# A change to a kernel

A Trainium2 kernel in raw Bass. Each change is traced through the code before it is run; then its result is given, and at the end why.

## The inputs

The reference program's inputs, by name, type and shape:

~~~text
x: float32 [32, 128, 128]
ctx_1024: float32 [32, 128, 128]
mask_BxS2_if1: int32 [32, 128]
mask_BxS2_ik1: int32 [32, 128]
L0_xattn_W0: float32 [128, 128]
L0_xattn_W1: float32 [128, 128]
L0_ffn_router_w: float32 [8, 128]
L0_ffn_w1: float32 [8, 512, 128]
L0_ffn_b1: float32 [8, 512]
L0_ffn_w2: float32 [8, 128, 512]
L0_ffn_b2: float32 [8, 128]
L1_xattn_Wq: float32 [128, 128]
L1_xattn_bq: float32 [128]
L1_xattn_Wk: float32 [128, 128]
L1_xattn_bk: float32 [128]
L1_xattn_Wv: float32 [128, 128]
L1_xattn_bv: float32 [128]
L1_xattn_Wp: float32 [128, 128]
L1_xattn_bp: float32 [128]
L1_ffn_router_w: float32 [8, 128]
L1_ffn_router_b: float32 [8]
L1_ffn_W: float32 [8, 128, 256]
L1_ffn_V: float32 [8, 128, 256]
L1_ffn_W_out: float32 [8, 256, 128]
L2_xattn_ln1_w: float32 [128]
L2_xattn_ln1_b: float32 [128]
L2_xattn_ln2_w: float32 [128]
L2_xattn_ln2_b: float32 [128]
L2_xattn_Wq: float32 [128, 1024]
L2_xattn_Wkv: float32 [128, 2048]
L2_xattn_Wo: float32 [1024, 128]
L2_ffn_gate_w: float32 [128, 8]
L2_ffn_gate_up_w: float32 [8, 128, 512]
L2_ffn_down_w: float32 [8, 256, 128]
L3_xattn_Wq_w: float32 [128, 128]
L3_xattn_Wq_b: float32 [128]
L3_xattn_Wk_w: float32 [128, 128]
L3_xattn_Wk_b: float32 [128]
L3_ffn_gate_w: float32 [128, 8]
L3_ffn_w1: float32 [8, 128, 512]
L3_ffn_b1: float32 [8, 512]
L3_ffn_w2: float32 [8, 512, 128]
L3_ffn_b2: float32 [8, 128]
~~~

## The kernel

This version passes the check below. Parts that the changes do not touch are left out, as marked.

~~~python
from contextlib import ExitStack
import concourse.bass as bass
from concourse import mybir
import numpy as np
ALU = mybir.AluOpType
ACT = mybir.ActivationFunctionType
AX = mybir.AxisListType
F32 = mybir.dt.float32
BF16 = mybir.dt.bfloat16
I32 = mybir.dt.int32
U32 = mybir.dt.uint32
F32R = mybir.dt.float32r
F16 = mybir.dt.float16
P = 128
# ... lines 15 to 44 left out
        self.counter, self.seen = counter, 0
# ... lines 46 to 53 left out
        self.counter.value = self.base + turns * len(self.names)
# ... lines 55 to 61 left out
        self.sem, self.value = sem, 0
def weave(bodies):
    bodies = list(bodies)
    while bodies:
        bodies = [b for b in bodies if next(b, "end") != "end"]
class Stream:
    def __init__(self, counters, pe=(), act=(), dve=(), pool=()):
        self.pe, self.act, self.dve, self.pool = counters
        self.PE, self.ACT, self.DVE, self.POOL = (Steps(c, n) for c, n in zip(counters, (pe, act, dve, pool)))
    def close(self, turns):
        for steps in (self.PE, self.ACT, self.DVE, self.POOL):
            steps.close(turns)
def build(nc, A, out):
    with ExitStack() as top:
        names = set()
        def sb_in(ctx, name, shape, dt=F32):
            while name in names:
                name += "_"
            names.add(name)
            return ctx.enter_context(nc.sbuf_tensor(name, shape, dt))
        def sb(name, shape, dt=F32):
            return sb_in(top, name, shape, dt)
        def counter(name):
            return Counter(top.enter_context(nc.semaphore(name)))
        ps = top.enter_context(nc.psum_tensor("psum_banks", [P, 8, 512], F32))
        bank = [ps[:, i, :] for i in range(8)]
        X = sb("x_rows", [P, B, P])
        PAIRED = sb("paired_rows", [P, 2 * B * P])
        XN = PAIRED[:, 0:B * P].rearrange("p (t d) -> p t d", d=P)
        Y1 = PAIRED[:, B * P:2 * B * P].rearrange("p (t d) -> p t d", d=P)
        YY = PAIRED[:, :].rearrange("p (t k d) -> p t k d", k=2, d=P)
        CT = sb("ctx_rows", [P, B, P])
        CTT = sb("ctx_turned", [P, B, P])
        SETA1 = sb("expert_w1_a", [P, E * HB])
        SETA2 = sb("expert_w2_a", [P, E * H1])
        SETB = sb("expert_w_b", [P, E * HB + E * H1])
        SETB1, SETB2 = SETB[:, 0:E * HB], SETB[:, E * HB:E * HB + E * H1]
        ident = sb("ident", [P, P])
        tri = sb("tri", [P, P], BF16)
        ones = sb("ones", [P, P], BF16)
        iota8 = sb("iota8", [P, E])
        blocks = sb("head_blocks", [P, P + 16])
        wsmall = sb("wsmall", [P, 8, P])
        router = sb("router", [P, 4, E])
        rows3 = sb("bias_rows", [3, 4 * P + P], BF16)
        late_b1 = sb("expert_b1_late", [P, E * H1 // P])
        cols = sb("bias_cols", [P, 6])
        MX = sb("top_logits", [P, B, E])
        IX = sb("top_experts", [P, B, E])
        LG = sb("logits", [P, B, E])
        POS = sb("slots", [P, 2, B], U32)
        SOURCE = sb("source_rows", [P, TILES_TOP2], U32)
        DEST = sb("pair_rows", [P, TILES_TOP2], U32)
        WT = sb("mix_weights", [P, 2, B])
        tile_expert = sb("tile_expert", [1, TILES_TOP2], I32)
        iota_tile = sb("iota_tile", [P, TILES_TOP2])
        row_number = sb("row_number", [P, B])
        spare_row = sb("spare_row", [P, TILES_TOP2])
        ctx_mv = sb("ctx_mean_var", [P, B, 2])
        ctx_rstd = sb("ctx_rstd", [P, B])
        mask = sb("mask_row", [1, B * P], BF16)
        xn = nc.dram_tensor("normed_rows_dram", [B * P, P], F32).ap()
        ys = nc.dram_tensor("expert_rows", [2 * B * P + TILES_TOP2 * P, P], F32).ap()
        bias_dram = nc.dram_tensor("bias_split", [3, BIAS_TOTAL], BF16).ap()
        mask_dram = nc.dram_tensor("mask_rows", [2, B * P], BF16).ap()
        loaded = counter("loaded")
        split_raw = counter("split_raw")
        masks_loaded = counter("masks_loaded")
        W = 4
        TURNS = NG // W
        x_loaded = [counter(f"x_loaded{w}") for w in range(W)]
        ctx_loaded = [counter(f"ctx_loaded{w}") for w in range(W)]
        first_weights = counter("first_weights")
        mask_words = counter("mask_words")
        mask_made = counter("mask_made")
        mask_row = counter("mask_row")
        bias_split_made = counter("bias_split_made")
        masks_split_made = counter("masks_split_made")
        stream_counters = [[counter(f"{n}{w}") for n in ("pe_step", "act_step", "dve_step", "pool_step")] for w in range(W)]
        ctx_copied = [counter(f"ctx_copied{w}") for w in range(W)]
        pe_done = counter("pe_done")
        act_done = counter("act_done")
# ... lines 144 to 150 stand in the diff
        tiles_marked = counter("tiles_marked")
        iotas_made = counter("iotas_made")
        pairs_summed = counter("pairs_summed")
        gathered = [counter("gathered_even"), counter("gathered_odd")]
        rows_here = counter("rows_here")
        pairs_here = [counter(f"pairs_here{w}") for w in range(W)]
        sorted_in = [counter(f"sorted_in{i}") for i in range(SLOTS)]
        tile_stored = [counter(f"tile_stored{i}") for i in range(SLOTS)]
        tile_scattered = [counter(f"tile_scattered{i}") for i in range(SLOTS)]
        rows_turned = counter("rows_turned")
        hidden_made = counter("hidden_made")
        expert_made = counter("expert_made")
        rows_turned_kept = counter("rows_turned_kept")
        gates_kept = counter("gates_kept")
        weights_placed = counter("weights_placed")
        b2_loaded = counter("b2_loaded")
        hidden_kept = counter("hidden_kept")
        expert_kept = counter("expert_kept")
        combined = counter("combined")
        stored = counter("stored")
        weights_a = counter("weights_a")
        weights_b = counter("weights_b")
        weights_x = counter("weights_x")
        probs_scaled = counter("probs_scaled")
        pairs_staged = counter("pairs_staged")
        pairs_combined = counter("pairs_combined")
        latents_normed = counter("latents_normed")
        context_normed = counter("context_normed")
        latents_turned = counter("latents_turned")
        context_turned = counter("context_turned")
        turned_kept = counter("turned_kept")
        scales_made = counter("scales_made")
        tail_ready = counter("tail_ready")
        tail_stored = counter("tail_stored")
        tail_turned_made = counter("tail_turned_made")
        tail_kept = counter("tail_kept")
        logits_made = counter("logits_made")
        logits_read = counter("logits_read")
        y_turned = counter("y_turned")
        y_hi = counter("y_hi")
        y_kept = counter("y_kept")
        y_added = counter("y_added")
        def group(t, g):
            return t[:, bass.ds(g * G, G), :]
        def flat(ap):
            return ap.rearrange("p a d -> p (a d)")
        wraw = Y1[:, 0:6, :]
        b1raw = flat(Y1[0:2 * E * H1 // P, 6:7, :])
        NBC = BIAS_TOTAL // P
        braw = sb("bias_raw", [P, NBC])
        mask_i = flat(XN[0:B, 0:1, :]).bitcast(I32)
        mask_b = flat(XN[0:B, 1:2, :]).bitcast(BF16)[:, 0:P]
        def group_rows(name, i, w):
            at = (i * W + w) * G
            return A[name][at:at + G].rearrange("t p d -> p t d")
        with ExitStack() as ph:
            block = ph.enter_context(nc.Block())
            @block.sync
            def _(sp):
                sp.dma_start(mask_i, A["mask_BxS2_if1"]).then_inc(mask_words.sem, 16)
                for w in range(W):
                    sp.dma_start(group(X, w), group_rows("x", 0, w)).then_inc(x_loaded[w].sem, 16)
                sp.wait_ge(mask_made.sem, 1)
                sp.dma_start(mask[:, :].rearrange("a (b s) -> a b s", b=B), mask_b).then_inc(mask_row.sem, 16)
                sp.dma_start(router[:, 0, :], A["L0_ffn_router_w"].rearrange("e h -> h e"), allow_slow_non_contiguous=True).then_inc(first_weights.sem, 16)
            @block.gpsimd
            def _(pool):
                for c in stream_counters:
                    pool.drain().then_inc(c[3].sem, 1)
                pool.memset(ident[:, :], 0.0).then_inc(pool_done.sem, 1)
                pool.wait_ge(pool_done.sem, 1)
                pool.affine_select(out=ident[:, :], in_=ident[:, :], compare_op=ALU.not_equal, fill=1.0, base=0,
                                   pattern=[[-1, P]], channel_multiplier=1)
                pool.memset(blocks[:, :], 1.0)
                pool.memset(tri[:, :], 1.0)
                pool.iota(iota8[:, :], [[1, E]], base=0, channel_multiplier=0, allow_small_or_imprecise_dtypes=True)
                pool.iota(iota_tile[:, :], [[1, TILES_TOP2]], base=0, channel_multiplier=0, allow_small_or_imprecise_dtypes=True)
                pool.iota(spare_row[:, :], [[P, TILES_TOP2]], base=2 * B * P, channel_multiplier=1, allow_small_or_imprecise_dtypes=True)
                pool.iota(row_number[:, :], [[P, B]], base=0, channel_multiplier=1, allow_small_or_imprecise_dtypes=True).then_inc(pool_done.sem, 1)
                pool.wait_ge(pool_done.sem, 2)
# ... lines 231 to 323 left out
        def stay_awake(pe, w, bank_, products):
            if w == 0:
                for _ in range(products):
                    pe.matmul(bank_[:, :], ones[:, :], ones[:, :].unsqueeze(1).to_broadcast([P, 4, P]), start=True, stop=True)
# ... lines 328 to 371 left out
            return lambda j: flat(X[:, bass.ds(g * G + j, 1), :])
        def tile_in(t):
            return lambda j: t[:, j, :]
        TAIL = dict(pe=["turn_tail", "logits"], act=["tail_turned", "tail_kept"], dve=["tail_normed", "logits_kept"])
        def norm_tiles(ph):
            return {"stats": sb_in(ph, "norm_stats", [P, W * G, 6]), "mv": sb_in(ph, "mean_var", [P, W * G, 2]),
                    "rstd": sb_in(ph, "rstd", [P, W * G]), "work": sb_in(ph, "newton", [P, 3, W * G])}
        def tail_tiles(ph, rows, turned, w):
            return {"rows": rows, "stream": w, "turned": turned, "mx": sb_in(ph, "tail_max", [P, G, E]),
                    "ix": sb_in(ph, "tail_index", [P, G, E], U32), "lg": sb_in(ph, "tail_logits", [P, G, E])}
        def tail_norms(dve, ch, i, SS, st, T, free=None):
            norm_all(dve, ch, st, lambda w: x_tile(i * W + w), lambda w: tile_in(T[w]["tl"]["rows"]),
                     lambda w, ins: ins.then_inc(SS[w].dve.sem, SS[w].DVE.tick("tail_normed")), free)
        def tail_dve(dve, ch, g, i, S, tl, logits_bank):
            dve.wait_ge(S.pe.sem, S.PE.at(i, "logits"))
            ch.link(dve.tensor_copy(flat(tl["lg"][:, :, :]), logits_bank[:, 0:G * E]))
            for j in range(G):
                ins = dve.max(tl["mx"][:, j, :], tl["lg"][:, j, :])
            ch.link(ins)
            for j in range(G):
                ins = dve.max_index(tl["ix"][:, j, :], tl["mx"][:, j, :], tl["lg"][:, j, :])
            dve.tensor_copy(flat(group(MX, g)), flat(tl["mx"][:, :, :]))
            dve.tensor_copy(flat(group(LG, g)), flat(tl["lg"][:, :, :]))
            ch.link()
            dve.tensor_copy(flat(group(IX, g)), flat(tl["ix"][:, :, :])).then_inc(S.dve.sem, S.DVE.tick("logits_kept"))
            yield
        def tail_pe(pe, i, S, tl, layer, turn_bank, logits_bank):
            stay_awake(pe, tl["stream"], turn_bank, TAIL_PRODUCTS)
            pe.wait_ge(S.dve.sem, S.DVE.at(i, "tail_normed"))
            for j in range(G):
                ins = pe.transpose(turn_bank[:, j * P:(j + 1) * P], tl["rows"][:, j, :], ident[:, :])
            ins.then_inc(S.pe.sem, S.PE.tick("turn_tail"))
            yield
            pe.wait_ge(S.act.sem, S.ACT.at(i, "tail_turned"))
            if layer == 1:
                for j in range(G):
                    pe.matmul(logits_bank[:, j * E:(j + 1) * E], ones[0:3, :], rows3[:, R_ROUTER:R_ROUTER + E],
                              start=(j == 0), stop=False, skip_group_check=True)
            for j in range(G):
                ins = pe.matmul(logits_bank[:, j * E:(j + 1) * E], tl["turned"][:, j, :], router[:, layer, :],
                                start=(layer != 1 and j == 0), stop=True, skip_group_check=True)
            ins.then_inc(S.pe.sem, S.PE.tick("logits"))
            yield
        def tail_act(act, g, i, S, tl, turn_bank):
            act.wait_ge(S.pe.sem, S.PE.at(i, "turn_tail"))
            act.copy(flat(tl["turned"][:, :, :]), turn_bank[:, :]).then_inc(S.act.sem, S.ACT.tick("tail_turned"))
            yield
            act.copy(flat(group(XN, g)), flat(tl["rows"][:, :, :])).then_inc(S.act.sem, S.ACT.tick("tail_kept"))
            yield
        def turn_before(steps, i):
            return i * len(steps.names) + steps.base
        def streams(pe=(), act=(), dve=(), pool=(), tail=True):
            t = TAIL if tail else {}
            return [Stream(c, list(pe) + t.get("pe", []), list(act) + t.get("act", []), list(dve) + t.get("dve", []),
                           list(pool) + t.get("pool", [])) for c in stream_counters]
        def carve(big, at, shape):
            n = int(np.prod(shape[1:]))
            v = big[:, at:at + n]
            return v.rearrange("p (a b) -> p a b", b=shape[2]) if len(shape) == 3 else v
        def turn_group(pe, bank_, src):
            for j in range(G):
                ins = pe.transpose(bank_[:, j * P:(j + 1) * P], src(j), ident[:, :])
            return ins
        def attention_0():
            with ExitStack() as ph:
                SS = streams(pe=["turn_ctx", "keys"] + [f"{n}{h}" for h in range(2) for n in ("turn_u", "scores", "turn_p", "mixed")],
                             act=["ctx_turned", "keys_kept"] + [f"{n}{h}" for h in range(2) for n in ("u_turned", "exp", "p_turned")],
                             dve=["u_normed", "max0", "u_new", "max1"], pool=["x_and_u"])
                T = []
                for w in range(W):
                    t = {"keys": carve(SETA1, w * 2 * G * P, [P, 2, G * P]), "cg": carve(SETA2, w * 2 * G * P, [P, G, P]),
                         "probsT": carve(SETA2, (2 * w + 1) * G * P, [P, G, P]), "u": sb_in(ph, "u_rows", [P, G, P]),
                         "uT": sb_in(ph, "u_turned", [P, G, P]), "probs": sb_in(ph, "probs", [P, G, P]),
                         "xu": sb_in(ph, "x_plus_u", [P, G, P]),
                         "sums": sb_in(ph, "sums", [P, 2, G]), "nmax": sb_in(ph, "neg_max", [P, 2, G]), "rinv": sb_in(ph, "rinv", [P, 2, G]),
                         "A": bank[2 * w], "B": bank[2 * w + 1]}
                    t["tl"] = tail_tiles(ph, t["u"], t["uT"], w)
                    T.append(t)
                st = norm_tiles(ph)
                bres = sb_in(ph, "bias_rest", [P, 2, NBC])
# ... lines 452 to 457 stand in the diff
                    load_the_rest(sp, bsp, mbf, mraw)
                @block.gpsimd
                def _(pool):
                    def copy_ctx(w, i, S, t):
                        pool.wait_ge(ctx_loaded[w].sem, i * 16 + 16)
                        pool.tensor_copy(flat(t["cg"]), flat(group(CT, i * W + w))).then_inc(ctx_copied[w].sem, 1)
                    def body(w, i, S, t, more):
                        g = i * W + w
                        if more:
                            pool.wait_ge(S.pe.sem, S.PE.at(i, "turn_ctx"))
                            copy_ctx(w, i + 1, S, t)
                        yield
                        pool.wait_ge(S.dve.sem, S.DVE.at(i, "u_new"))
                        pool.tensor_tensor(flat(t["xu"][:, :, :]), flat(t["u"][:, :, :]), flat(group(X, g)), ALU.add).then_inc(S.pool.sem, S.POOL.tick("x_and_u"))
                        yield
                    for w in range(W):
                        copy_ctx(w, 0, SS[w], T[w])
                    pool.wait_ge(split_raw.sem, split_raw.value)
                    pool.tensor_scalar(mbf[:, 1, :], mraw[:, 1, :], 0.0, MASKED, ALU.is_equal, ALU.mult).then_inc(masks_split_made.sem, 1)
                    pool.tensor_copy(bsp[:, 0, :], braw[:, :]).then_inc(bias_split_made.sem, 1)
                    pool.drain()
                    pool.tensor_tensor(bres[:, 0, :], braw[:, :], bsp[:, 0, :], ALU.subtract)
                    pool.drain()
                    pool.tensor_copy(bsp[:, 1, :], bres[:, 0, :]).then_inc(bias_split_made.sem, 1)
                    pool.drain()
                    pool.tensor_tensor(bres[:, 1, :], bres[:, 0, :], bsp[:, 1, :], ALU.subtract)
                    pool.drain()
                    pool.tensor_copy(bsp[:, 2, :], bres[:, 1, :]).then_inc(bias_split_made.sem, 1)
                    with pool.Fori(0, TURNS - 1) as i:
                        weave(body(w, i, SS[w], T[w], True) for w in range(W))
                    weave(body(w, TURNS - 1, SS[w], T[w], False) for w in range(W))
                @block.tensor
                def _(pe):
                    def body(w, i, S, t):
                        g, A_, B_ = i * W + w, t["A"], t["B"]
                        pe.wait_ge(S.dve.sem, turn_before(S.DVE, i))
                        pe.wait_ge(ctx_copied[w].sem, i + (ctx_copied[w].value + 1))
                        turn_group(pe, A_, tile_in(t["cg"])).then_inc(S.pe.sem, S.PE.tick("turn_ctx"))
                        yield
                        pe.wait_ge(S.act.sem, S.ACT.at(i, "ctx_turned"))
                        for h, b_ in ((0, B_), (1, A_)):
                            ins = pe.matmul(b_[:, :], wsmall[:, h, :], flat(group(CTT, g)), start=True, stop=True)
                        ins.then_inc(S.pe.sem, S.PE.tick("keys"))
# ... lines 501 to 507 stand in the diff
                            pe.matmul(A_[:, :], ones[0:1, :], mask[:, bass.ds(g * (G * P), G * P)], start=True, stop=False, skip_group_check=True)
                            yield
                            pe.wait_ge(S.act.sem, S.ACT.at(i, f"u_turned{h}"))
                            for j in range(G):
                                ins = pe.matmul(A_[:, j * P:(j + 1) * P], t["uT"][:, j, :], t["keys"][:, h, j * P:(j + 1) * P], start=False, stop=True, skip_group_check=True)
                            ins.then_inc(S.pe.sem, S.PE.tick(f"scores{h}"))
                            yield
                            pe.wait_ge(S.act.sem, S.ACT.at(i, f"exp{h}"))
                            turn_group(pe, B_, tile_in(t["probs"])).then_inc(S.pe.sem, S.PE.tick(f"turn_p{h}"))
                            yield
                            pe.wait_ge(S.act.sem, S.ACT.at(i, f"p_turned{h}"))
                            for j in range(G):
                                ins = pe.matmul(A_[:, j * P:(j + 1) * P], t["probsT"][:, j, :], flat(CT[:, bass.ds(g * G + j, 1), :]), start=True, stop=True)
                            ins.then_inc(S.pe.sem, S.PE.tick(f"mixed{h}"))
                            yield
                        yield from tail_pe(pe, i, S, t["tl"], 0, B_, A_)
                    pe.wait_ge(mask_row.sem, 16)
                    pe.wait_ge(first_weights.sem, 48)
                    with pe.Fori(0, TURNS) as i:
                        weave(body(w, i, SS[w], T[w]) for w in range(W))
                @block.scalar
                def _(act):
                    def body(w, i, S, t):
                        g, A_, B_ = i * W + w, t["A"], t["B"]
                        act.wait_ge(S.pe.sem, S.PE.at(i, "turn_ctx"))
                        act.copy(flat(group(CTT, g)), A_[:, :]).then_inc(S.act.sem, S.ACT.tick("ctx_turned"))
                        yield
                        act.wait_ge(S.pe.sem, S.PE.at(i, "keys"))
                        act.copy(t["keys"][:, 0, :], B_[:, :])
                        act.copy(t["keys"][:, 1, :], A_[:, :]).then_inc(S.act.sem, S.ACT.tick("keys_kept"))
                        yield
                        for h in range(2):
                            act.wait_ge(S.pe.sem, S.PE.at(i, f"turn_u{h}"))
                            act.copy(flat(t["uT"][:, :, :]), B_[:, :]).then_inc(S.act.sem, S.ACT.tick(f"u_turned{h}"))
                            yield
                            act.wait_ge(S.dve.sem, S.DVE.at(i, f"max{h}"))
                            for j in range(G):
                                ins = act.activation(t["probs"][:, j, :], A_[:, j * P:(j + 1) * P], ACT.Exp, bias=t["nmax"][:, h, j:j + 1], accum_out=t["sums"][:, h, j:j + 1])
                            ins.then_inc(S.act.sem, S.ACT.tick(f"exp{h}"))
                            yield
                            act.wait_ge(S.pe.sem, S.PE.at(i, f"turn_p{h}"))
                            act.copy(flat(t["probsT"]), B_[:, :]).then_inc(S.act.sem, S.ACT.tick(f"p_turned{h}"))
                            yield
                        yield from tail_act(act, g, i, S, t["tl"], B_)
                    with act.Fori(0, TURNS) as i:
                        weave(body(w, i, SS[w], T[w]) for w in range(W))
                @block.vector
                def _(dve):
                    ch = Chain(dve)
                    def body(w, i, S, t):
                        g, A_ = i * W + w, t["A"]
                        for h in range(2):
                            dve.wait_ge(S.pe.sem, S.PE.at(i, f"scores{h}"))
                            dve.tensor_reduce(t["nmax"][:, h, :], A_[:, :].rearrange("p (j l) -> p j l", j=G), AX.X, ALU.max, negate=True).then_inc(S.dve.sem, S.DVE.tick(f"max{h}"))
                            yield
                            dve.wait_ge(S.act.sem, S.ACT.at(i, f"exp{h}"))
                            ch.link(dve.reciprocal(t["rinv"][:, h, :], t["sums"][:, h, :]))
                            yield
                            dve.wait_ge(S.pe.sem, S.PE.at(i, f"mixed{h}"))
                            if h == 1:
                                dve.wait_ge(S.pool.sem, S.POOL.at(i, "x_and_u"))
                            for j in range(G):
                                dst, add = (t["u"][:, j, :], t["u"][:, j, :]) if h == 0 else (x_tile(g)(j), t["xu"][:, j, :])
                                ins = dve.scalar_tensor_tensor(dst, A_[:, j * P:(j + 1) * P], t["rinv"][:, h, j:j + 1], add, ALU.mult, ALU.add)
                            if h == 0:
# ... lines 573 to 578 stand in the diff
                                 lambda w: dve.wait_ge(SS[w].act.sem, turn_before(SS[w].ACT, i)),
                                 lambda w: dve.wait_ge(x_loaded[w].sem, i * 16 + 16), norm_begun)
                        weave(body(w, i, SS[w], T[w]) for w in range(W))
                        tail_norms(dve, ch, i, SS, st, T)
                        weave(tail_dve(dve, ch, i * W + w, i, SS[w], T[w]["tl"], T[w]["A"]) for w in range(W))
                close_streams(SS, ctx=True)
        attention_0()
        EIGHT = 8
        HEADS, HD = 16, 64
        INNER = HEADS * HD
        MADE = 14
        head_raw = flat(Y1[:, 0:24, :])
        head_o = flat(Y1[:, 24:32, :])
        head_turned = SETA1[:, 0:24 * P]
        wqk = carve(SETA2, 2048, [P, HEADS, P])
        wvo = carve(SETA2, 0, [P, HEADS, P])
        CHOICES = {0: 2, 1: 2, 2: 2, 3: 1}
        TURNED = 19
        def route(layer, top, capacity):
            n_tiles = {0: TILES_TOP2, 1: TILES_CAP, 2: TILES_TOP2, 3: TILES_TOP1}[layer]
            with ExitStack() as ph:
                oh = sb_in(ph, "one_hot", [P, 2, B, E])
                ohb = sb_in(ph, "one_hot_bf", [P, B, E], BF16)
                tot = sb_in(ph, "totals", [P, B, E])
                run = sb_in(ph, "running", [P, B, E])
                pos = sb_in(ph, "positions", [P, B, E])
                tmp = sb_in(ph, "picked", [P, B, E])
                zeros = sb_in(ph, "zeros", [P, B])
                posf = sb_in(ph, "slot_f", [P, 2, B])
                keep = sb_in(ph, "kept", [P, 2, B])
                small = sb_in(ph, "tile_counts", [P, 4, E])
                cnt_i = sb_in(ph, "count_bits", [P, E], I32)
                expo = sb_in(ph, "exp_logits", [P, B, E])
                slot_i = sb_in(ph, "slot_bits", [P, top * B], I32)
                slot_f = sb_in(ph, "slot_value", [P, B, top])
                slot_tile = sb_in(ph, "slot_tile", [P, top * B])
                tile_h = sb_in(ph, "slot_tile_half", [P, top * B], F16)
                row_h = sb_in(ph, "slot_row_half", [P, top * B], F16)
                from_middle = sb_in(ph, "row_from_middle", [P, B, top], F16)
                slot_iota = sb_in(ph, "iota_slot_by_eights", [P, P, EIGHT], F16)
                tile_iota = sb_in(ph, "iota_tile_by_eights", [P, n_tiles, EIGHT], F16)
                hot_row = sb_in(ph, "hot_slot_row", [P, 2, P, EIGHT], F16)
                hot_tile = sb_in(ph, "hot_tile", [P, 2, n_tiles, EIGHT], F16)
                row_at_tile = sb_in(ph, "row_at_tile", [P, 2, n_tiles, EIGHT], F16)
                pair_found = sb_in(ph, "pair_found", [P, n_tiles])
                pair_used = sb_in(ph, "pair_used", [P, n_tiles])
                pair_second = sb_in(ph, "pair_second", [P, n_tiles])
                pair_spare = sb_in(ph, "pair_spare", [P, n_tiles])
                tcmp = sb_in(ph, "tile_compare", [1, TILES_TOP2, E])
                tsum = sb_in(ph, "tile_sum", [1, TILES_TOP2])
                block = ph.enter_context(nc.Block())
                PAIRS = top * B
                marked0, summed0, iotas0 = tiles_marked.value, pairs_summed.value, iotas_made.value
                if layer != 2:
                    @block.sync
                    def _(sp):
                        sp.dma_start(xn.rearrange("(t p) d -> p t d", p=P), XN[:, :, :]).then_inc(rows_stored.sem, 16)
                        sp.wait_ge(rows_stored.sem, rows_stored.value + 16)
                def eights(eng, eight):
                    for s in range(2):
                        eight(s, s, True)
                    with eng.Fori(1, PAIRS // EIGHT // 2) as i:
                        for s in range(2):
                            eight(i * 2 + s, s, False)
                @block.gpsimd
                def _(pool):
                    pool.iota(slot_iota[:, :, :], [[1, P], [0, EIGHT]], base=0, channel_multiplier=0, allow_small_or_imprecise_dtypes=True)
                    pool.iota(tile_iota[:, :, :], [[1, n_tiles], [0, EIGHT]], base=0, channel_multiplier=0, allow_small_or_imprecise_dtypes=True).then_inc(iotas_made.sem, 1)
                dv, pv, av = dve_done.value, pe_done.value, act_done.value
                @block.vector
                def _(dve):
                    ch = Chain(dve)
                    def eight(i, s, first):
                        if not first:
                            dve.wait_ge(pairs_summed.sem, i + (summed0 - 1))
                        def by_tile(col, n):
                            return col[:, bass.ds(i * EIGHT, EIGHT)].unsqueeze(1).to_broadcast([P, n, EIGHT])
                        dve.tensor_tensor(hot_tile[:, s, :, :], tile_iota[:, :, :], by_tile(tile_h, n_tiles), ALU.is_equal)
                        ch.link(dve.tensor_tensor(hot_row[:, s, :, :], slot_iota[:, :, :], by_tile(row_h, P), ALU.is_equal))
                        dve.tensor_tensor(row_at_tile[:, s, :, :], hot_tile[:, s, :, :], by_tile(from_middle[:, :, :].rearrange("p b k -> p (b k)"), n_tiles),
# ... lines 659 to 1104 left out
        def attention_1(layer_before):
            with ExitStack() as ph:
# ... lines 1107 to 1144 left out
                def _(dve):
# ... lines 1146 to 1161 left out
                    def body(w, i, S, t):
                        g, A_, B_ = i * W + w, t["A"], t["B"]
                        yield from soft_heads(i, S, t, A_[:, :], "q", 0)
                        dve.wait_ge(S.pe.sem, S.PE.at(i, "kv"))
                        dve.tensor_tensor(t["kvm"][:, :, 0:P], A_[:, :].rearrange("p (j c) -> p j c", c=P), blocks[:, 0:P].unsqueeze(1).to_broadcast([P, G, P]), ALU.mult)
                        dve.tensor_tensor(t["kvm"][:, :, P:VX], B_[:, 0:G].unsqueeze(2).to_broadcast([P, G, 16]),
# ... lines 1168 to 1170 left out
                        ch.link(dve.reciprocal(t["dinv"][:, :], B_[:, 0:G * 16]))
                        o = flat(t["u"][:, :, :])
                        ch.link(dve.tensor_tensor(heads(o), heads(A_[:, :]), wide(t["dinv"][:, :]), ALU.mult))
# ... lines 1174 to 1176 left out
                        dve.tensor_tensor(flat(group(X, g)), flat(group(X, g)), A_[:, :], ALU.add)
# ... lines 1178 to 1190 left out
                def _(act):
                    def body(w, i, S, t):
                        g, A_, B_ = i * W + w, t["A"], t["B"]
                        def keep(step, name, dst):
                            act.wait_ge(S.pe.sem, S.PE.at(i, step))
                            act.copy(flat(t[dst][:, :, :]), B_[:, :]).then_inc(S.act.sem, S.ACT.tick(name))
# ... lines 1197 to 1211 left out
                        yield from tail_act(act, g, i, S, t["tl"], B_)
# ... lines 1213 to 1215 left out
                def _(pe):
# ... lines 1217 to 1223 left out
                    def body(w, i, S, t):
                        g, A_, B_ = i * W + w, t["A"], t["B"]
                        pe.wait_ge(S.dve.sem, turn_before(S.DVE, i))
                        pe.wait_ge(ctx_copied[w].sem, i + (ctx_copied[w].value + 1))
                        biased(A_, 1, t["ctx"], wsmall[:, 3, :]).then_inc(S.pe.sem, S.PE.tick("k"))
                        biased(B_, 2, t["ctx"], wsmall[:, 4, :]).then_inc(S.pe.sem, S.PE.tick("v"))
# ... lines 1230 to 1232 left out
                        stay_awake(pe, w, B_, HEAD_PRODUCTS)
                        pe.wait_ge(S.dve.sem, S.DVE.at(i, "u_normed"))
                        turn_group(pe, B_, tile_in(t["u"])).then_inc(S.pe.sem, S.PE.tick("turn_u"))
                        yield
                        pe.wait_ge(S.act.sem, S.ACT.at(i, "u_turned"))
                        biased(A_, 0, t["uT"], wsmall[:, 2, :]).then_inc(S.pe.sem, S.PE.tick("q"))
                        yield
                        pe.wait_ge(S.dve.sem, S.DVE.at(i, "q_soft"))
                        turn_group(pe, B_, lambda j: t["q"][:, j * P:(j + 1) * P]).then_inc(S.pe.sem, S.PE.tick("turn_q"))
                        for j in range(G):
                            pe.matmul(A_[:, j * P:(j + 1) * P], t["k"][:, j * P:(j + 1) * P], t["v"][:, j, :], start=True, stop=True)
                        yield
                        pe.wait_ge(S.act.sem, S.ACT.at(i, "q_turned"))
                        for j in range(G):
                            ins = pe.matmul(B_[:, j:j + 1], t["k"][:, j * P:(j + 1) * P], one[:, :], start=True, stop=True)
# ... lines 1248 to 1250 left out
                        for j in range(G):
                            pe.matmul(A_[:, j * P:(j + 1) * P], t["qT"][:, j, :], t["kvm"][:, j, 0:P], start=True, stop=True)
                            ins = pe.matmul(B_[:, j * 16:(j + 1) * 16], t["qT"][:, j, :], t["kvm"][:, j, P:VX], start=True, stop=True)
# ... lines 1254 to 1256 left out
                        turn_group(pe, B_, tile_in(t["u"])).then_inc(S.pe.sem, S.PE.tick("turn_o"))
                        yield
                        pe.wait_ge(S.act.sem, S.ACT.at(i, "o_turned"))
                        biased(A_, 3, t["uT"], wsmall[:, 5, :]).then_inc(S.pe.sem, S.PE.tick("proj"))
                        yield
                        yield from tail_pe(pe, i, S, t["tl"], 1, B_, A_)
# ... lines 1263 to 1268 left out
        def attention_2(layer_before):
            assert layer_before in SCATTERED
            with ExitStack() as ph:
# ... lines 1272 to 1553 left out
                def aggregate(dve, ch, halves):
                    for half in halves:
# ... lines 1556 to 1683 left out
        def attention_3(layer_before):
            SCALE = float(P) ** -0.5
            with ExitStack() as ph:
# ... lines 1687 to 1710 left out
                def _(pe):
                    def body(w, i, S, t):
                        g, A_, B_ = i * W + w, t["A"], t["B"]
                        pe.wait_ge(S.dve.sem, turn_before(S.DVE, i))
                        pe.matmul(A_[:, :], wsmall[:, 7, :], flat(group(CTT, g)), start=True, stop=True).then_inc(S.pe.sem, S.PE.tick("k"))
                        yield
                        pe.wait_ge(norm_begun.sem, i + (norm_begun.value + 1))
                        stay_awake(pe, w, B_, HEAD_PRODUCTS)
                        pe.wait_ge(S.dve.sem, S.DVE.at(i, "u_normed"))
                        turn_group(pe, B_, tile_in(t["u"])).then_inc(S.pe.sem, S.PE.tick("turn_u"))
                        yield
                        pe.wait_ge(S.act.sem, S.ACT.at(i, "u_turned"))
                        pe.matmul(B_[:, :], wsmall[:, 6, :], flat(t["uT"][:, :, :]), start=True, stop=True).then_inc(S.pe.sem, S.PE.tick("q"))
                        pe.matmul(A_[:, :], ones[0:1, :], mask[:, bass.ds(g * (G * P), G * P)], start=True, stop=False, skip_group_check=True)
                        yield
                        pe.wait_ge(S.act.sem, S.ACT.at(i, "q_kept"))
                        for j in range(G):
                            ins = pe.matmul(A_[:, j * P:(j + 1) * P], t["qT"][:, j, :], t["kT"][:, j, :], start=False, stop=True, skip_group_check=True)
# ... lines 1729 to 1731 left out
                        turn_group(pe, B_, tile_in(t["probs"])).then_inc(S.pe.sem, S.PE.tick("turn_p"))
                        yield
                        pe.wait_ge(S.act.sem, S.ACT.at(i, "p_turned"))
                        for j in range(G):
                            ins = pe.matmul(A_[:, j * P:(j + 1) * P], t["probsT"][:, j, :], flat(CT[:, bass.ds(g * G + j, 1), :]), start=True, stop=True)
                        ins.then_inc(S.pe.sem, S.PE.tick("mixed"))
                        yield
                        yield from tail_pe(pe, i, S, t["tl"], 3, B_, A_)
# ... lines 1740 to 1743 left out
                def _(act):
                    def body(w, i, S, t):
                        g, A_, B_ = i * W + w, t["A"], t["B"]
                        act.wait_ge(S.pe.sem, S.PE.at(i, "k"))
                        act.activation(flat(t["kT"]), A_[:, :], ACT.Identity, bias=cols[:, 1:2]).then_inc(S.act.sem, S.ACT.tick("k_kept"))
                        yield
                        act.wait_ge(S.pe.sem, S.PE.at(i, "turn_u"))
                        act.copy(flat(t["uT"][:, :, :]), B_[:, :]).then_inc(S.act.sem, S.ACT.tick("u_turned"))
                        yield
                        act.wait_ge(S.pe.sem, S.PE.at(i, "q"))
                        act.activation(flat(t["qT"]), B_[:, :], ACT.Identity, bias=cols[:, 0:1]).then_inc(S.act.sem, S.ACT.tick("q_kept"))
                        yield
                        act.wait_ge(S.dve.sem, S.DVE.at(i, "max"))
                        for j in range(G):
                            ins = act.activation(t["probs"][:, j, :], A_[:, j * P:(j + 1) * P], ACT.Exp, bias=t["nmax"][:, j:j + 1], scale=SCALE, accum_out=t["sums"][:, j:j + 1])
# ... lines 1759 to 1761 left out
                        act.copy(flat(t["probsT"]), B_[:, :]).then_inc(S.act.sem, S.ACT.tick("p_turned"))
                        yield
                        yield from tail_act(act, g, i, S, t["tl"], B_)
# ... lines 1765 to 1767 left out
                def _(dve):
                    ch = Chain(dve)
                    def body(w, i, S, t):
                        g, A_ = i * W + w, t["A"]
                        dve.wait_ge(S.pe.sem, S.PE.at(i, "scores"))
                        ch.link(dve.tensor_reduce(t["nmax"][:, :], A_[:, :].rearrange("p (j l) -> p j l", j=G), AX.X, ALU.max, negate=True))
# ... lines 1774 to 1779 left out
                        for j in range(G):
                            xt = x_tile(g)(j)
                            dve.scalar_tensor_tensor(xt, A_[:, j * P:(j + 1) * P], t["rinv"][:, j:j + 1], xt, ALU.mult, ALU.add)
# ... lines 1783 to 1822 left out
~~~

## The check

Each version is built for the chip and then run in the instruction-level simulator with its race detector on. The run must end, and the outputs must be finite and agree with the reference within bounds. A version can fail by a data race, a semaphore race, a deadlock, NaN or inf, wrong values, a read of memory that it has not written, or a refusal by the build. The simulator fills memory that was never written with NaN and refuses most reads of bytes that still belong to an earlier tile.

## Change 1, to the kernel above

~~~diff
--- before.py
+++ after.py
@@ -144,7 +144,7 @@
         dve_done = counter("dve_done")
         pool_done = counter("pool_done")
         norm_begun = counter("norm_begun")
-        TAIL_PRODUCTS, HEAD_PRODUCTS = 36, 32
+        TAIL_PRODUCTS, HEAD_PRODUCTS, HALF_PRODUCTS = 36, 32, 24
         bias_stored = counter("bias_stored")
         rows_loaded = counter("rows_loaded")
         rows_stored = counter("rows_stored")
@@ -452,6 +452,7 @@
                 bsp = sb_in(ph, "bias_split_sb", [P, 3, NBC], BF16)
                 mraw = sb_in(ph, "mask_raw", [P, 2, B], I32)
                 mbf = sb_in(ph, "mask_bf", [P, 2, B], BF16)
+                halves = sb_in(ph, "awake_halves", [P, 2 * P], F32R)
                 block = ph.enter_context(nc.Block())
                 @block.sync
                 def _(sp):
@@ -501,7 +502,10 @@
                         yield
                         pe.wait_ge(S.act.sem, S.ACT.at(i, "keys_kept"))
                         pe.wait_ge(norm_begun.sem, i + (norm_begun.value + 1))
-                        stay_awake(pe, w, B_, HEAD_PRODUCTS // 2)
+                        if w == 0:
+                            for _ in range(HALF_PRODUCTS):
+                                pe.matmul(B_[:, 0:2 * P], halves[0:P // 2, 0:P], halves[0:P // 2, :], start=True, stop=True)
+                                pe.matmul(A_[:, 0:2 * P], halves[P // 2:P, 0:P], halves[P // 2:P, :], start=True, stop=True)
                         for h in range(2):
                             pe.wait_ge(S.dve.sem, S.DVE.at(i, ("u_normed", "u_new")[h]))
                             turn_group(pe, B_, tile_in(t["u"])).then_inc(S.pe.sem, S.PE.tick(f"turn_u{h}"))
@@ -573,6 +577,7 @@
                                 ins.then_inc(S.dve.sem, S.DVE.tick("u_new"))
                             yield
                         ch.link()
+                    dve.memset(halves[:, :].bitcast(F32), 1.0)
                     with dve.Fori(0, TURNS) as i:
                         norm_all(dve, ch, st, lambda w: x_tile(i * W + w), lambda w: tile_in(T[w]["u"]),
                                  lambda w, ins: ins.then_inc(SS[w].dve.sem, SS[w].DVE.tick("u_normed")),
~~~

### Trace

1. Hunks in order.
 - Constants: adds HALF_PRODUCTS = 24.
 - attention_0 tiles: adds `halves`, [128, 256] F32R, 1,024 bytes per partition.
 - PE body: replaces 16 awake products into B_ with 24 pairs, stream 0 only. The first of each pair goes to `B_[:, 0:256]` from partitions 0-63, the second to `A_[:, 0:256]` from partitions 64-127.
 - Vector: one memset of `halves` through an F32 view, before the Fori. No semaphore is added.

2. Shapes. The stationary operand is `halves[0:64, 0:128]`, so K=64, M=128. The moving operand is [64, 256], so N=256. The output is [128, 256] fp32, 1,024 bytes of a 2,048-byte bank. The second product starts at partition 64, a legal row position, with both inputs starting there. F32R on both sides matches, and N is even. The memset writes 256 four-byte elements to SBUF from the Vector engine, which may write it.

3. Who writes `halves` before PE reads it? Only `dve.memset(halves[:, :].bitcast(F32), 1.0)`, covering all 128 partitions and all 256 columns. It carries no increment. PE's nearest wait is `pe.wait_ge(norm_begun.sem, i + (norm_begun.value + 1))`: with value 0 at this first phase, 1 at i=0 and 2 at i=1. `norm_begun` is handed to `norm_all`, whose body is left out. That call is in the vector block after the memset, so its increment comes from a later Vector instruction. The Trainium skill's TensorE page calls the Vector queue strict FIFO, and its DVE page says a following op does not normally start until the pipe empties, but also warns that this is no visibility fence for a direct read-after-write.

4. Does that warning reach this read? PE needs no neighbouring Vector result; it waits for an attached increment of a later op. It also waits earlier in stream 0 for `keys_kept`, which does not involve the memset. With an increment attached to a norm instruction that completes after the memset, all ones have landed. The exact instruction carrying norm_begun is left out; the printed placement supports the order.

5. Is A_ of stream 0, bank 0, free when the pairs begin? Before them, `keys` wrote h=0 to B_ and h=1 to A_. ScalarE copies B_, then A_, and attaches `keys_kept` to the A_ copy. PE waits on it, and the queue is FIFO, so both reads are over. Vector's `max0` reads A_ only after `scores0`, and its mixed read comes later still. No other engine touches banks 0 or 1 here.

6. Could different row tiles meet in one bank? Within pairs, rows 0-63 go only to bank 1, rows 64-127 only to bank 0. Pair 1, pair 12 and pair 24 repeat this mapping. Before them, `keys` uses all 128 rows and has been read out. Afterwards come `u_normed` and `turn_group` into B_, with K=128. Then the mask product from `ones[0:1, :]` goes to A_ at row 0. The last A_ product used rows 64-127, but four full-array transposes stand between. They share its row groups, so an overlap is unlikely.

7. Does the discarded sum spoil accumulation? Each half product has start=True, replacing values with 64.0 in columns 0-255. The transposes overwrite B_. The mask product covers all 512 columns of A_ with start=True, then scores use start=False. Columns 256-511 hold finite keys until overwritten. Scores are unchanged.

8. Loop turns. At i=1 PE first waits `turn_before(S.DVE, i)`, and the later `keys_kept` again clears both banks. `halves` is never rewritten after the one memset, so no read-before-overwrite hazard arises. Removing the old call drops no wait: `stay_awake` contains only products. TAIL_PRODUCTS and HEAD_PRODUCTS keep their other users.

9. Space grows by 1 KiB only in attention_0; the total cannot be formed, since B, E, HB and H1 are left out.

10. Is an F32R read of bytes produced under an F32 dtype accepted? The value 1.0 is exact in any rounded form, so values are safe. A builder check demanding that the producer write F32R would refuse it. The Trainium skill does not say, and no printed line shows another F32R operand. This stays the open risk.

11. Weighing: no certain fault follows. The riskiest new access is PE's read of `halves`, closed by the norm_begun wait; the new A_ write is closed by `keys_kept`. The forecast is a pass, with refusal over the F32R operand as the main alternative.

Verdict before the run: it passes the check (chance of passing: 60 in 100).

### Result

The version failed with a data race.

~~~text
RaceCondition: Single-core race (core 0)
READ(awake_halves) without proper synchronization with prior op WRITE(awake_halves) which is DVE instruction #4, but this READ is only synchronized with DVE instructions through #3.
Prior Instruction I-983 : DVE Memset out=[dt.float32@awake_halves_set:[[256, 128], [1, 256]]] mode=Const constant=1065353216 
Current Instruction I-350 :  PE Matmult wait:S[norm_begun]>=R[PE_tmp_265] out=[dt.float32@psum_banks_set+512:[[4096, 128], [1, 256]]] in=[dt.float32r@awake_halves_set:[[256, 64], [1, 256]], dt.float32r@awake_halves_set:[[256, 64], [1, 128]]] start_tensor_calc=True stop_tensor_calc=True tile_size=(64, 128) tile_position=(0, 0) 
~~~

## Trying a fix

The message sets the PE product, which reads `halves[0:64, ...]` after waiting on `norm_begun`, against the Vector memset, DVE instruction #4. PE is ordered only behind DVE instructions through #3, so its waits do not cover the memset. `dve.memset(halves[:, :].bitcast(F32), 1.0)`, added by the change, carries no increment, and no PE wait names it. Step 3 took `norm_begun` to cover it by queue order. That increment stands on a left-out line and likely does not signal completion of earlier Vector writes. A repair has to put an increment on the memset and a PE wait in front of the first product. `halves` is written once, so one wait before PE's `Fori` serves both row halves and all turns. A counter of its own leaves the count of `dve_done` alone.

~~~diff
--- before.py
+++ after.py
@@ -146,4 +146,5 @@
         norm_begun = counter("norm_begun")
         TAIL_PRODUCTS, HEAD_PRODUCTS, HALF_PRODUCTS = 36, 32, 24
+        halves_made = counter("halves_made")
         bias_stored = counter("bias_stored")
         rows_loaded = counter("rows_loaded")
@@ -527,4 +528,5 @@
                         yield from tail_pe(pe, i, S, t["tl"], 0, B_, A_)
                     pe.wait_ge(mask_row.sem, 16)
+                    pe.wait_ge(halves_made.sem, 1)
                     pe.wait_ge(first_weights.sem, 48)
                     with pe.Fori(0, TURNS) as i:
@@ -578,5 +580,5 @@
                             yield
                         ch.link()
-                    dve.memset(halves[:, :].bitcast(F32), 1.0)
+                    dve.memset(halves[:, :].bitcast(F32), 1.0).then_inc(halves_made.sem, 1)
                     with dve.Fori(0, TURNS) as i:
                         norm_all(dve, ch, st, lambda w: x_tile(i * W + w), lambda w: tile_in(T[w]["u"]),
~~~

The increment fires when the memset completes, and PE waits for it before its loop, so every read of `halves` follows the write. The memset stands before the Vector loop and needs nothing from PE, so no cycle of waits forms. The patch takes one more semaphore, whose total rests on left-out lines. The F32R operand already reached the race detector; a later refusal or a race over bank 0 remains possible but less likely. Chance of passing: 85 in 100.

The patched version passed the check.

The run confirms that an increment on the memset and a wait on it close the race; it was not run on a chip. The patch cures the fault. The wait stands before PE's loop, so PE's context transposes and key products now also wait for the memset. The try's "A repair has to put an increment on the memset and a PE wait in front of the first product" is too strict: a wait by Vector itself for the memset's completion, before the call that gives `norm_begun`, would order that increment after the write as well; this was not run. "Step 3 took `norm_begun` to cover it" is wrong: step 4 drew that conclusion. What carries `norm_begun` was guessed from left-out lines.

## Why change 1 failed

The rule that decides the case is that a read on another engine needs a wait on an increment that stands for the write's completion. It comes from the run: an increment from somewhere in the call after the fill was not accepted as covering it. Before the change no such tile existed: `stay_awake` read `ones`, whose fill stands on left-out lines.

The version was not run on a chip. As step 7 says, the sums of these products are discarded, so a stale read of `halves` would not reach the outputs through them; the race is one of order all the same. The Trainium skill's VectorE page says that the DRAIN gap is no visibility fence, measured between consecutive DVE operations.

The trace in hindsight. Step 3 quoted the right write and noted "It carries no increment". Step 4 then closed the question with "With an increment attached to a norm instruction that completes after the memset, all ones have landed". That took for granted what the left-out lines attach the increment to. Step 11 repeated the closure.

The printed code gave hints: `u_normed` is waited for only after the products. The kernel also follows Vector operations with `ch.link(...)` before dependent ones in `tail_dve`, and puts `pool.drain()` between dependent Pool operations. Both are signs that queue order alone is not relied on.

Step 10's open risk is settled for build and simulator: the patched version keeps the `F32R` tile written through an F32 view, and it passed.

To carry over. When a change adds a one-time fill on one engine for another engine to read, check that the reader waits on the fill's own increment, or on one that is ordered after the fill's completion, for example by a wait on the filling engine; here the wait on `norm_begun`, which is handed to a call that follows the fill, was not accepted as proof.
